# A change to a kernel

A Trainium2 kernel in Tile. Each change is traced through the code before it is run; then its result is given, and at the end why.

## The inputs

The reference program's inputs, by name, type and shape:

~~~text
L0_attn_x: float32 [16, 256, 128]
L0_attn_W_in: float32 [128, 256]
L0_attn_conv_x_w: float32 [4, 1, 128]
L0_attn_conv_x_b: float32 [128]
L0_attn_conv_z_w: float32 [4, 1, 128]
L0_attn_conv_z_b: float32 [128]
L0_attn_W_xdbl: float32 [128, 96]
L0_attn_W_dt: float32 [64, 128]
L0_attn_inv_dt: float32 [128]
L0_attn_D: float32 [128]
L0_attn_W_out: float32 [256, 128]
L0_attn_b_out: float32 [128]
L0_ffn_Wqkv: float32 [6, 128, 3072]
L0_ffn_q_scale: float32 [6, 64]
L0_ffn_k_scale: float32 [6, 64]
L0_ffn_Wo: float32 [6, 1024, 128]
L0_ffn_ln_g: float32 [6, 128]
L0_ffn_ln_b: float32 [6, 128]
L0_ffn_W1: float32 [6, 128, 682]
L0_ffn_b1: float32 [6, 682]
L0_ffn_W2: float32 [6, 341, 128]
L0_ffn_b2: float32 [6, 128]
~~~

## The kernel

This version passes the check below. Lines that stand in the diff are not repeated here, as marked.

~~~python
from contextlib import ExitStack
import concourse.bass as bass
import concourse.tile as tile
from concourse import mybir
from concourse._compat import with_exitstack
# ... lines 6 to 11 stand in the diff
B, L, DM = 16, 256, 128
NT = B * L
DEPTH = 6
H, DH, W = 16, 64, 32
NP = H // 2
DI = 341
CH = [(0, 128), (128, 128), (256, DI - 256)]
NS, DTR = 16, 64
# ... lines 20 to 25 stand in the diff
    PSUM = bass.MemoryType.PSUM
    const = ctx.enter_context(tc.tile_pool(name="const", bufs=1))
    wts = ctx.enter_context(tc.tile_pool(name="wts", bufs=1))
# ... lines 29 to 56 stand in the diff
    rot = const.tile([128, NB, 4, DH], FP, name="rot")
    nc.gpsimd.dma_start(out=rot, in_=a["rot"])
    lnp = const.tile([128, 2, DEPTH], FP, name="lnp")
    nc.gpsimd.dma_start(out=lnp, in_=a["ln"])
    b1 = const.tile([128, DEPTH, 6], FP, name="b1")
    nc.gpsimd.dma_start(out=b1, in_=a["b1"])
    b2 = const.tile([128, DEPTH], FP, name="b2")
    nc.gpsimd.dma_start(out=b2, in_=a["b2"])
    w_in = const.tile([128, 2 * DM], FP, name="w_in")
    nc.gpsimd.dma_start(out=w_in, in_=a["W_in"])
    w_xd = const.tile([128, DTR + 2 * NS], FP, name="w_xd")
    nc.gpsimd.dma_start(out=w_xd, in_=a["W_xdbl"])
    w_dt = const.tile([DTR, DM], FP, name="w_dt")
    nc.gpsimd.dma_start(out=w_dt, in_=a["W_dt"])
    w_out = const.tile([128, 2, DM], FP, name="w_out")
    nc.gpsimd.dma_start(out=w_out, in_=a["W_out"].rearrange("(c p) m -> p c m", p=128))
    mp = const.tile([128, 13], FP, name="mp")
    nc.gpsimd.dma_start(out=mp, in_=a["mp"])
    wqkv_of, wo_of, ffw_of, tab_of = {}, {}, {}, {}
    def load_wqkv(layer, i):
        w = wts.tile([128, H * DH], FP, name=f"wqkv{i}")
# ... lines 78 to 84 stand in the diff
        w1 = wts.tile([128, 2 * DI], FP, name="w1")
        nc.sync.dma_start(out=w1, in_=a["W1"][layer])
        w2 = wts.tile([128, 3, DM], FP, name="w2")
        for c, (c0, n) in enumerate(CH):
            nc.sync.dma_start(out=w2[0:n, c, :], in_=a["W2"][layer, c0 : c0 + n, :])
        ffw_of[layer] = w1, w2
    def load_tab(layer):
        qks = wts.tile([128, 4 * DH], FP, name="qks", bufs=2)
        nc.gpsimd.dma_start(out=qks, in_=a["qks"][layer].partition_broadcast(128))
        tab = wts.tile([128, NB, 4 * DH], FP, name="tab", bufs=2)
        nc.vector.tensor_tensor(
            tab,
            rot.rearrange("p n f d -> p n (f d)"),
            qks.unsqueeze(1).to_broadcast([128, NB, 4 * DH]),
# ... lines 99 to 238 stand in the diff
        w1, w2 = ffw_of[layer]
        pt = bank("pt1")
        for i in range(4):
            c0 = (i % NB) * 128
# ... lines 243 to 253 stand in the diff
        nc.scalar.activation(
            xn, pt, AF.Identity,
            bias=lnp[:, 1, layer : layer + 1], scale=lnp[:, 0, layer : layer + 1],
# ... lines 257 to 265 stand in the diff
                    w1[:, i * DI + c0 : i * DI + c0 + n],
                    xn,
                    start=True,
                    stop=True,
                )
            gl = ff.tile([128, G], FP, name="gl", bufs=2)
            nc.scalar.activation(
                gl[0:n], ph[0:n, G : 2 * G], AF.Gelu, bias=b1[0:n, layer, 3 + c : 4 + c]
            )
            nc.vector.scalar_tensor_tensor(
                u[0:n, c, :],
                ph[0:n, 0:G],
                b1[0:n, layer, c : c + 1],
                gl[0:n],
                ALU.add,
                ALU.mult,
            )
        yield
        yield
        po = bank("po")
        for c, (c0, n) in enumerate(CH):
            nc.tensor.matmul(po, w2[0:n, c, :], u[0:n, c, :], start=(c == 0), stop=(c == 2))
        for hh, o in halves:
            res = xT[hh, 2 * g : 2 * g + 2, o : o + L]
            nc.vector.scalar_tensor_tensor(
                res,
                po[hh].rearrange("p (s t) -> p s t", s=2),
                b2[hh, layer : layer + 1],
                res,
                ALU.add,
                ALU.add,
            )
        if layer == DEPTH - 1:
            ending.append(g)
# ... lines 300 to 310 stand in the diff
            nc.tensor.transpose(pt[:, cc], sg[:, cc], ident)
        nc.vector.tensor_tensor(xr, pt.rearrange("p (n d) -> p n d", n=4), xr, ALU.add)
# ... lines 313 to 321 stand in the diff
        nc.gpsimd.memset(t[:, :, 0:W], 0.0)
    def product(n, i, pq):
        b = blocks[n]
# ... lines 325 to 332 stand in the diff
            cc = slice(c * 512, (c + 1) * 512)
# ... lines 334 to 343 stand in the diff
        tab = tab_of[b["layer"]]
        cos = tab[:, blk, 2 * i * DH : (2 * i + 1) * DH]
        sin = tab[:, blk, (2 * i + 1) * DH : (2 * i + 2) * DH]
        t1 = p.tile([128, 1024], FP, name="t1", bufs=4)
        nc.vector.tensor_tensor(
            t1.rearrange("p (h d) -> p h d", h=H),
            pq.rearrange("p (h d) -> p h d", h=H),
# ... lines 351 to 357 stand in the diff
            sin.rearrange("p (f d) -> p f d", f=2)
            .unsqueeze(1)
            .to_broadcast([128, H, 2, DH // 2]),
            ALU.mult,
        )
        nc.gpsimd.tensor_tensor(t1, t1, t2, ALU.add)
        b.setdefault("qk", []).append(t1)
# ... lines 365 to 374 stand in the diff
        v2 = v2s[blk]
        for r in range(2):
            o = r * 64
            if blk:
                before = vts[blk - 1].rearrange("p r c d -> p r (c d)")
                nc.sync.dma_start(out=v2[o : o + W, 0, :], in_=before[96:128, r, :])
            nc.sync.dma_start(out=v2[o + W : o + 64, 0, :], in_=vt[0:W, r, :])
            for j in range(1, 4):
# ... lines 383 to 405 stand in the diff
            nc.tensor.transpose(pt[:, cc], of[:, cc], ident)
        nc.scalar.copy(to, pt.rearrange("p (c t) -> p c t", c=NP))
    def turn(n):
        b = blocks[n]
# ... lines 410 to 432 stand in the diff
                k0 = blk * 128 + j * W
                for r in range(2):
                    rr = slice(r * 64, (r + 1) * 64)
                    nc.tensor.matmul(
                        sc4[jj, r, c, :],
                        qT[rr, c, jj],
                        kT[rr, c, k0 : k0 + 64],
                        start=False,
                        stop=True,
                        skip_group_check=True,
                    )
        top = p.tile([128, 2, NP], FP, name="top", bufs=2)
        nc.vector.tensor_reduce(
            top.rearrange("p r c -> p (r c)"),
            pscore.rearrange("p (h k) -> p h k", h=H),
# ... lines 448 to 506 stand in the diff
            nc.tensor.matmul(
                pw[:, 0:128],
                wo[:, c, :],
                b["oT"][:, c, :],
                start=(c == 0),
                stop=(c == NP - 1),
            )
        t0 = b["blk"] * 128
        for hh, o in halves:
# ... lines 516 to 522 stand in the diff
                next(feeds[0])
            except StopIteration:
# ... lines 525 to 530 stand in the diff
            if 0 <= n + 3 <= 5:
                first_norm(n + 5)
# ... lines 533 to 538 stand in the diff
            do(project, 3, 0)
# ... lines 540 to 555 stand in the diff
            if n >= 0 and n % 4 == 3:
                feeds.append(feed_forward(n // BL, n % BL // 4))
        for _ in scan:
            pass
        while feeds:
            feed()
        for g in ending:
            end(g)
def _constants():
    import numpy as np
    f = np.float32
# ... lines 567 to 573 stand in the diff
    freqs = t[:, None] * inv_freq[None, :]
    freqs = np.concatenate([freqs, freqs], -1)
    base = (half + f(0.4 * DH)) / f(1.4 * DH)
    power = (t - f(L // 2)) / f(W // 2)
    scale = base[None, :] ** power[:, None]
    scale = np.concatenate([scale, scale], -1)
    cos, sin = np.cos(freqs), np.sin(freqs)
    sin = np.concatenate([-sin[:, : DH // 2], sin[:, DH // 2 :]], -1)
    inv = f(1) / scale
    inv = f(8) * inv
    rot = np.stack([cos * scale, sin * scale, cos * inv, sin * inv], 1).astype(f)
    rot = rot.reshape(NB, 128, 4, DH).transpose(1, 0, 2, 3)
    return np.ascontiguousarray(mask), np.ascontiguousarray(rot)
def _laid_out(i):
    import numpy as np
    def n(name):
        return np.asarray(i[name])
    mask, rot = _constants()
    qs, ks = n("L0_ffn_q_scale"), n("L0_ffn_k_scale")
    def halves_swapped(s):
        return np.concatenate([s[:, DH // 2 :], s[:, : DH // 2]], -1)
    b1 = np.zeros((128, DEPTH, 6), np.float32)
    for part in range(2):
        for c, (c0, m) in enumerate(CH):
            at = part * DI + c0
            b1[:m, :, 3 * part + c] = n("L0_ffn_b1")[:, at : at + m].T
    mp = [n("L0_attn_conv_x_w")[:, 0, :].T, n("L0_attn_conv_x_b")[:, None]]
    mp += [n("L0_attn_conv_z_w")[:, 0, :].T, n("L0_attn_conv_z_b")[:, None]]
    mp += [n(f"L0_attn_{k}")[:, None] for k in ("inv_dt", "D", "b_out")]
    arrays = {
        "x": n("L0_attn_x").reshape(NT, DM),
        "W_in": n("L0_attn_W_in"),
        "W_xdbl": n("L0_attn_W_xdbl"),
        "W_dt": n("L0_attn_W_dt"),
        "W_out": n("L0_attn_W_out"),
        "mp": np.concatenate(mp, 1),
        "Wqkv": n("L0_ffn_Wqkv"),
        "Wo": n("L0_ffn_Wo"),
        "W1": n("L0_ffn_W1"),
        "W2": n("L0_ffn_W2"),
        "qks": np.concatenate([qs, halves_swapped(qs), ks, halves_swapped(ks)], 1),
        "ln": np.stack([n("L0_ffn_ln_g").T, n("L0_ffn_ln_b").T], 1),
        "b1": b1,
        "b2": n("L0_ffn_b2").T,
        "mask": mask,
        "rot": rot,
    }
    return {k: np.ascontiguousarray(v) for k, v in arrays.items()}
def kernel(**inputs):
    import concourse.bacc as bacc
    from concourse.bass_utils import run_bass_kernel_spmd as run
    nc = bacc.Bacc("TRN2", target_bir_lowering=False, num_devices=1)
    arrays = _laid_out(inputs)
    aps = {
        k: nc.dram_tensor(f"in_{k}", v.shape, mybir.dt.from_np(v.dtype), kind="ExternalInput").ap()
        for k, v in arrays.items()
    }
    out = nc.dram_tensor("out", (NT, DM), FP, kind="ExternalOutput").ap()
    with tile.TileContext(nc) as tc:
        tile_kernel(tc, aps, out)
    r = run(nc, [{f"in_{k}": v for k, v in arrays.items()}], core_ids=[0])
    return r.results[0]["out"].reshape(B, L, DM)
~~~

## The check

Each version is built for the chip and then run in the instruction-level simulator with its race detector on. The run must end, and the outputs must be finite and agree with the reference within bounds. A version can fail by a data race, a semaphore race, a deadlock, NaN or inf, wrong values, a read of memory that it has not written, or a refusal by the build. The simulator fills memory that was never written with NaN and refuses most reads of bytes that still belong to an earlier tile. Tile gives a tile its slot at its first write; tiles of one tag take their slots in the order in which the code first writes them, while other ready work may be reordered; a deadlock over slots is found when the kernel is built.

## Change 1, to the kernel above

~~~diff
--- before.py
+++ after.py
@@ -6,6 +6,7 @@
 from concourse.masks import make_identity
 FP = mybir.dt.float32
 BF = mybir.dt.bfloat16
+I32 = mybir.dt.int32
 AF = mybir.ActivationFunctionType
 ALU = mybir.AluOpType
 AX = mybir.AxisListType
@@ -20,6 +21,7 @@
 G = 512
 NG = NT // G
 NB = L // 128
+VW = DH + 1
 @with_exitstack
 def tile_kernel(ctx: ExitStack, tc: tile.TileContext, a, out):
     nc = tc.nc
@@ -29,28 +31,25 @@
     p = ctx.enter_context(tc.tile_pool(name="at", bufs=1))
     ff = ctx.enter_context(tc.tile_pool(name="ff", bufs=1))
     mb = ctx.enter_context(tc.tile_pool(name="mb", bufs=1))
-    psx = ctx.enter_context(tc.tile_pool(name="psx", bufs=2, space=PSUM))
-    psy = ctx.enter_context(tc.tile_pool(name="psy", bufs=1, space=PSUM))
+    far = ctx.enter_context(tc.tile_pool(name="far", bufs=2, space=bass.MemoryType.DRAM))
+    pst = ctx.enter_context(tc.tile_pool(name="pst", bufs=1, space=PSUM))
     psz = ctx.enter_context(tc.tile_pool(name="psz", bufs=2, space=PSUM))
-    def two_x(name):
-        return psx.tile([128, 1024], FP, name=name, tag="x")
-    def two_y(name):
-        return psy.tile([128, 1024], FP, name=name, tag="y")
+    def pair(name, which):
+        return pst.tile([128, 1024], FP, name=name, tag=which)
     def bank(name):
         return psz.tile([128, G], FP, name=name, tag="z")
     xT = const.tile([128, B, L + 1], FP, name="xT")
     nc.gpsimd.memset(xT[64:128, :, 0:1], 0.0)
     halves = ((slice(0, 64), 0), (slice(64, 128), 1))
-    sT = const.tile([128, NT], FP, name="sT")
     x_rows = a["x"].rearrange("(n p) d -> p n d", p=128)
     out_rows = out.rearrange("(n p) d -> p n d", p=128)
     ident = const.tile([128, 128], FP, name="ident")
     make_identity(nc, ident)
-    mhalf = const.tile([128, 2 * H], FP, name="mhalf")
+    mhalf = const.tile([128, 4], FP, name="mhalf")
     nc.gpsimd.memset(mhalf, -0.5)
-    mask_f = p.tile([128, 2, 64], FP, name="mask_f")
+    mask_f = p.tile([128, 3, 64], FP, name="mask_f")
     nc.gpsimd.dma_start(out=mask_f, in_=a["mask"])
-    mask = const.tile([128, 2, 64], BF, name="mask")
+    mask = const.tile([128, 3, 64], BF, name="mask")
     nc.vector.tensor_copy(mask, mask_f)
     ident_h = const.tile([128, 128], BF, name="ident_h")
     nc.vector.tensor_copy(ident_h, ident)
@@ -78,7 +77,7 @@
         nc.sync.dma_start(out=w, in_=a["Wqkv"][layer, :, i * 1024 : (i + 1) * 1024])
         wqkv_of[layer, i] = w
     def load_wo(layer):
-        wo = wts.tile([128, NP, DM], FP, name="wo")
+        wo = wts.tile([128, NP, DM], FP, name="wo", bufs=2)
         nc.sync.dma_start(out=wo, in_=a["Wo"][layer].rearrange("(c p) m -> p c m", p=128))
         wo_of[layer] = wo
     def load_ffn_weights(layer):
@@ -99,140 +98,169 @@
             ALU.mult,
         )
         tab_of[layer] = tab
-    def row_stats(pool, xt):
-        mv = pool.tile([128, 4, 2], FP, name="mv", bufs=2)
-        for i in range(4):
+    def bn_rows(pool, mv, xt, which):
+        for i in which:
             st = pool.tile([128, 6], FP, name="st", bufs=2)
             nc.vector.bn_stats(st, xt[:, i, :])
             nc.vector.bn_aggr(mv[:, i, :], st)
+    def row_rstd(pool, mv):
         rstd = pool.tile([128, 4], FP, name="rstd", bufs=2)
         nc.vector.tensor_scalar_add(rstd, mv[:, :, 1], 1e-5)
-        nc.gpsimd.tensor_tensor(rstd, rstd, mhalf[:, 0:4], ALU.pow)
-        return mv, rstd
-    def row_norm(xt, mv, rstd, name):
-        normed(xt, mv, rstd)
-        return turned(xt, name)
-    def normed(xt, mv, rstd):
+        nc.gpsimd.tensor_tensor(rstd, rstd, mhalf, ALU.pow)
+        return rstd
+    def row_stats(pool, xt):
+        mv = pool.tile([128, 4, 2], FP, name="mv", bufs=2)
+        bn_rows(pool, mv, xt, range(4))
+        return mv, row_rstd(pool, mv)
+    def normed(pool, to, xt, mv, rstd):
+        shift = pool.tile([128, 4], FP, name="shift", bufs=2)
+        nc.vector.scalar_tensor_tensor(shift, mv[:, :, 0], -1.0, rstd, ALU.mult, ALU.mult)
         for i in range(4):
-            nc.vector.tensor_scalar(
-                xt[:, i, :], xt[:, i, :], mv[:, i, 0:1], rstd[:, i : i + 1],
-                ALU.subtract, ALU.mult,
+            nc.scalar.activation(
+                to[:, i, :], xt[:, i, :], AF.Identity,
+                bias=shift[:, i : i + 1], scale=rstd[:, i : i + 1],
             )
     def turned(xt, name):
         pt = bank(name)
         for i in range(4):
             nc.tensor.transpose(pt[:, i * 128 : (i + 1) * 128], xt[:, i, :], ident)
         return pt
-    def load_rows(pool, g, name):
-        xt = pool.tile([128, 4, DM], FP, name=name)
+    def load_rows(pool, g, name, tag=None):
+        xt = pool.tile([128, 4, DM], FP, name=name, tag=tag or name)
         nc.sync.dma_start(out=xt, in_=x_rows[:, 4 * g : 4 * g + 4, :])
         return xt
     def first_norm(g):
         xt = load_rows(ff, g, "xt")
-        pt = row_norm(xt, *row_stats(ff, xt), "pt1")
+        normed(ff, xt, xt, *row_stats(ff, xt))
+        pt = turned(xt, "pt1")
         for hh, o in halves:
             nc.scalar.copy(
                 xT[hh, 2 * g : 2 * g + 2, o : o + L], pt[hh].rearrange("p (s t) -> p s t", s=2)
             )
-    def scan_branch():
-        for g in range(NG):
-            xt = load_rows(mb, g, "xt_")
+    s_of = {}
+    def before_scan(g, to):
+        xt = load_rows(mb, g, "xt_", "pad")
+        yield
+        mv = mb.tile([128, 4, 2], FP, name="mv", bufs=2)
+        bn_rows(mb, mv, xt, range(2))
+        yield
+        bn_rows(mb, mv, xt, range(2, 4))
+        stats = mv, row_rstd(mb, mv)
+        yield
+        normed(mb, xt, xt, *stats)
+        yield
+        pt = turned(xt, "pt1")
+        xg = mb.tile([128, G], FP, name="xg", tag="q")
+        nc.scalar.copy(xg, pt)
+        yield
+        cvs = []
+        for half in range(2):
+            pz = bank("pz")
+            nc.tensor.matmul(
+                pz, w_in[:, half * 128 : (half + 1) * 128], xg, start=True, stop=True
+            )
+            pad = mb.tile([128, 2, L + 3], FP, name="pad", tag="pad")
+            nc.gpsimd.memset(pad[:, :, 0:1], 0.0)
+            nc.gpsimd.memset(pad[:, :, L + 1 : L + 3], 0.0)
+            nc.scalar.copy(pad[:, :, 1 : L + 1], pz.rearrange("p (s t) -> p s t", s=2))
             yield
-            stats = row_stats(mb, xt)
-            yield
-            pt = row_norm(xt, *stats, "pt1")
-            xg = mb.tile([128, G], FP, name="xg")
-            nc.scalar.copy(xg, pt)
-            yield
-            cvs = []
-            for half in range(2):
-                pz = bank("pz")
-                nc.tensor.matmul(
-                    pz, w_in[:, half * 128 : (half + 1) * 128], xg, start=True, stop=True
-                )
-                pad = mb.tile([128, 2, L + 3], FP, name="pad")
-                nc.gpsimd.memset(pad[:, :, 0:1], 0.0)
-                nc.gpsimd.memset(pad[:, :, L + 1 : L + 3], 0.0)
-                nc.scalar.copy(pad[:, :, 1 : L + 1], pz.rearrange("p (s t) -> p s t", s=2))
-                cv = mb.tile([128, 2, L], FP, name=f"cv{half}")
-                k0 = 5 * half
-                nc.vector.tensor_scalar(
-                    cv, pad[:, :, 0:L], mp[:, k0 : k0 + 1], mp[:, k0 + 4 : k0 + 5],
+            cv = mb.tile([128, 2, L], FP, name=f"cv{half}")
+            k0 = 5 * half
+            nc.vector.tensor_scalar(
+                cv, pad[:, :, 0:L], mp[:, k0 : k0 + 1], mp[:, k0 + 4 : k0 + 5],
+                ALU.mult, ALU.add,
+            )
+            for k in range(1, 4):
+                nc.vector.scalar_tensor_tensor(
+                    cv, pad[:, :, k : k + L], mp[:, k0 + k : k0 + k + 1], cv,
                     ALU.mult, ALU.add,
                 )
-                for k in range(1, 4):
-                    nc.vector.scalar_tensor_tensor(
-                        cv, pad[:, :, k : k + L], mp[:, k0 + k : k0 + k + 1], cv,
-                        ALU.mult, ALU.add,
-                    )
-                cvs.append(cv.rearrange("p s t -> p (s t)"))
+                if k == 1:
+                    yield
+            cvs.append(cv.rearrange("p s t -> p (s t)"))
+            yield
+        for cv in cvs:
+            nc.scalar.activation(cv, cv, AF.Silu)
+        u, z = cvs
+        to["z"] = far.tile([128, G], FP, name="z")
+        nc.sync.dma_start(out=to["z"], in_=z)
+        yield
+        pl = bank("pl")
+        nc.tensor.matmul(pl[0 : DTR + 2 * NS], w_xd, u, start=True, stop=True)
+        low = mb.tile([DTR + 2 * NS, G], FP, name="low", tag="w")
+        nc.scalar.copy(low, pl[0 : DTR + 2 * NS])
+        rows = to["rows"] = far.tile([2, NS, G], FP, name="rows")
+        nc.sync.dma_start(
+            out=rows.rearrange("r n t -> (r n) t"), in_=low[DTR : DTR + 2 * NS]
+        )
+        yield
+        pd = bank("pd")
+        nc.tensor.matmul(pd, w_dt, low[0:DTR], start=True, stop=True)
+        delta = v = mb.tile([128, G], FP, name="v", bufs=2)
+        nc.vector.tensor_scalar(v, pd, mp[:, 10:11], mp[:, 10:11], ALU.add, ALU.add)
+        e = mb.tile([128, G], FP, name="e")
+        nc.scalar.activation(e, v, AF.Abs)
+        nc.scalar.activation(e, e, AF.Exp, scale=-1.0)
+        yield
+        w = mb.tile([128, G], FP, name="w", tag="w")
+        nc.vector.tensor_scalar_add(w, e, 2.0)
+        nc.vector.reciprocal(w[:, 0:L], w[:, 0:L])
+        yield
+        nc.vector.reciprocal(w[:, L:G], w[:, L:G])
+        nc.gpsimd.tensor_tensor(w, w, e, ALU.mult)
+        w2_ = e
+        nc.gpsimd.tensor_tensor(w2_, w, w, ALU.mult)
+        yield
+        q = mb.tile([128, G], FP, name="q", tag="q")
+        nc.vector.tensor_scalar_mul(q, w2_, 1.0 / 17.0)
+        for k in range(7, 0, -1):
+            nc.vector.scalar_tensor_tensor(q, q, 1.0 / (2 * k + 1), w2_, ALU.add, ALU.mult)
+            if k in (5, 3):
                 yield
-            for cv in cvs:
-                nc.scalar.activation(cv, cv, AF.Silu)
-            u, z = cvs
+        yield
+        nc.vector.scalar_tensor_tensor(q, q, 1.0, w, ALU.add, ALU.mult)
+        nc.vector.tensor_scalar_max(v, v, 0.0)
+        nc.vector.scalar_tensor_tensor(delta, q, 2.0, v, ALU.mult, ALU.add)
+        yield
+        du = mb.tile([128, G], FP, name="du", bufs=2)
+        nc.vector.tensor_tensor(du, delta, u, ALU.mult)
+        nc.gpsimd.memset(delta[:, L : L + 1], 1e30)
+        y = mb.tile([128, G], FP, name="y", bufs=2)
+        nc.vector.tensor_scalar_mul(y, u, mp[:, 11:12])
+        to.update(delta=delta, du=du, y=y)
+        yield
+    def states(g, of):
+        rows, delta, du, y = of["rows"], of["delta"], of["du"], of["y"]
+        bc, dA, hs = {}, {}, {}
+        for n in range(-2, NS + 1):
+            if n + 2 < NS:
+                bc[n + 2] = mb.tile([128, 2, G], FP, name="bc", bufs=3)
+                nc.sync.dma_start(out=bc[n + 2], in_=rows[:, n + 2, :].partition_broadcast(128))
+            if 0 <= n - 1:
+                nc.gpsimd.tensor_tensor(hs[n - 1], bc[n - 1][:, 1, :], hs[n - 1], ALU.mult)
+                nc.gpsimd.tensor_tensor(y, y, hs[n - 1], ALU.add)
+            if 0 <= n < NS:
+                hs[n] = mb.tile([128, G], FP, name="hs", bufs=2)
+                nc.vector.tensor_tensor_scan(
+                    hs[n], dA[n], bc[n][:, 0, :], 0.0, ALU.mult, ALU.add
+                )
+            if 0 <= n + 1 < NS:
+                dA[n + 1] = mb.tile([128, G], FP, name="dA", bufs=2)
+                nc.scalar.activation(dA[n + 1], delta, AF.Exp, scale=-float(n + 2))
+                nc.gpsimd.tensor_tensor(
+                    bc[n + 1][:, 0, :], bc[n + 1][:, 0, :], du, ALU.mult
+                )
+            if n == NS - 1:
+                z = of["zt"] = mb.tile([128, G], FP, name="z", tag="pad")
+                nc.sync.dma_start(out=z, in_=of["z"])
             yield
-            pl = bank("pl")
-            nc.tensor.matmul(pl[0:DTR], w_xd[:, 0:DTR], u, start=True, stop=True)
-            low = mb.tile([DTR, G], FP, name="w")
-            nc.scalar.copy(low, pl[0:DTR])
-            yield
-            pd = bank("pd")
-            nc.tensor.matmul(pd, w_dt, low, start=True, stop=True)
-            delta = v = mb.tile([128, G], FP, name="v")
-            nc.vector.tensor_scalar(v, pd, mp[:, 10:11], mp[:, 10:11], ALU.add, ALU.add)
-            e = mb.tile([128, G], FP, name="e")
-            nc.scalar.activation(e, v, AF.Abs)
-            nc.scalar.activation(e, e, AF.Exp, scale=-1.0)
-            yield
-            w = mb.tile([128, G], FP, name="w")
-            nc.vector.tensor_scalar_add(w, e, 2.0)
-            nc.vector.reciprocal(w, w)
-            yield
-            nc.gpsimd.tensor_tensor(w, w, e, ALU.mult)
-            w2_ = e
-            nc.gpsimd.tensor_tensor(w2_, w, w, ALU.mult)
-            yield
-            q = mb.tile([128, G], FP, name="q")
-            nc.vector.tensor_scalar_mul(q, w2_, 1.0 / 17.0)
-            for k in range(7, 0, -1):
-                nc.vector.scalar_tensor_tensor(
-                    q, q, 1.0 / (2 * k + 1), w2_, ALU.add, ALU.mult
-                )
-                if k == 4:
-                    yield
-            yield
-            nc.vector.scalar_tensor_tensor(q, q, 1.0, w, ALU.add, ALU.mult)
-            nc.vector.tensor_scalar_max(v, v, 0.0)
-            nc.vector.scalar_tensor_tensor(delta, q, 2.0, v, ALU.mult, ALU.add)
-            du = mb.tile([128, G], FP, name="du")
-            nc.vector.tensor_tensor(du, delta, u, ALU.mult)
-            nc.gpsimd.memset(delta[:, L : L + 1], 1e30)
-            y = mb.tile([128, G], FP, name="xg")
-            nc.vector.tensor_scalar_mul(y, u, mp[:, 11:12])
-            yield
-            for n in range(NS):
-                pb, pc = bank("pb"), bank("pc")
-                for to, col in ((pb, DTR + n), (pc, DTR + NS + n)):
-                    nc.tensor.matmul(
-                        to, w_xd[:, col : col + 1].to_broadcast([128, 128]), u,
-                        start=True, stop=True,
-                    )
-                dA = mb.tile([128, G], FP, name="dA", bufs=2)
-                nc.scalar.activation(dA, delta, AF.Exp, scale=-float(n + 1))
-                dBu = mb.tile([128, G], FP, name="dBu")
-                nc.vector.tensor_tensor(dBu, pb, du, ALU.mult)
-                hs = mb.tile([128, G], FP, name="hs", bufs=2)
-                nc.vector.tensor_tensor_scan(hs, dA, dBu, 0.0, ALU.mult, ALU.add)
-                nc.vector.tensor_tensor(hs, pc, hs, ALU.mult)
-                nc.gpsimd.tensor_tensor(y, y, hs, ALU.add)
-                yield
-            po = bank("po")
-            nc.tensor.matmul(po, w_out[:, 0, :], y, start=True, stop=False)
-            nc.tensor.matmul(po, w_out[:, 1, :], z, start=False, stop=True)
-            nc.scalar.activation(
-                sT[:, g * G : (g + 1) * G], po, AF.Identity, bias=mp[:, 12:13]
-            )
-            yield
+        po = bank("po")
+        nc.tensor.matmul(po, w_out[:, 0, :], y, start=True, stop=False)
+        nc.tensor.matmul(po, w_out[:, 1, :], of["zt"], start=False, stop=True)
+        nc.scalar.activation(y, po, AF.Identity, bias=mp[:, 12:13])
+        s_of[g] = far.tile([128, G], FP, name="s", bufs=NG)
+        nc.sync.dma_start(out=s_of[g], in_=y)
+        yield
     def feed_forward(layer, g):
         if g == 0:
             load_ffn_weights(layer)
@@ -243,11 +271,12 @@
             nc.tensor.transpose(
                 pt[:, i * 128 : (i + 1) * 128], xT[:, 2 * g + i // NB, c0 : c0 + 128], ident
             )
+        pt = pt.rearrange("p (n d) -> p n d", n=4)
+        stats = row_stats(ff, pt)
+        yield
         xt = ff.tile([128, 4, DM], FP, name="xt")
-        nc.scalar.copy(xt, pt.rearrange("p (n d) -> p n d", n=4))
-        stats = row_stats(ff, xt)
-        yield
-        normed(xt, *stats)
+        normed(ff, xt, pt, *stats)
+        yield
         yield
         pt = turned(xt, "pt1")
         xn = ff.tile([128, G], FP, name="xn")
@@ -257,9 +286,10 @@
         )
         yield
         yield
+        yield
         u = ff.tile([128, 3, G], FP, name="u")
         for c, (c0, n) in enumerate(CH):
-            ph = two_y("ph") if c == 1 else two_x("ph")
+            ph = pair("ph", "cab"[c])
             for i in range(2):
                 nc.tensor.matmul(
                     ph[0:n, i * G : (i + 1) * G],
@@ -300,11 +330,13 @@
         yield
     def end(g):
         xr = load_rows(ff, g, "xr")
+        sT = ff.tile([128, G], FP, name="sT")
+        nc.sync.dma_start(out=sT, in_=s_of[g])
         sg = ff.tile([128, 2, L], FP, name="xn")
         for hh, o in halves:
             nc.scalar.activation(sg[hh], xT[hh, 2 * g : 2 * g + 2, o : o + L], AF.Silu)
         sg = sg.rearrange("p s t -> p (s t)")
-        nc.vector.tensor_tensor(sg, sg, sT[:, g * G : (g + 1) * G], ALU.mult)
+        nc.vector.tensor_tensor(sg, sg, sT, ALU.mult)
         pt = bank("pt1")
         for i in range(4):
             cc = slice(i * 128, (i + 1) * 128)
@@ -313,9 +345,11 @@
         nc.sync.dma_start(out=out_rows[:, 4 * g : 4 * g + 4, :], in_=xr)
     BL = B * NB
     blocks = [dict(layer=n // BL, s=n % BL // NB, blk=n % NB) for n in range(DEPTH * BL)]
-    vts = [const.tile([128, 2, NP, DH], FP, name=f"vt{i}") for i in range(NB)]
-    v2s = [const.tile([128, 4, NP * DH], FP, name=f"v2{i}") for i in range(NB)]
+    vts = [const.tile([128, 2, NP, VW], FP, name=f"vt{i}") for i in range(NB)]
+    v2s = [const.tile([128, 4, NP * VW], FP, name=f"v2{i}") for i in range(NB)]
     kTs = [const.tile([128, NP, W + L], FP, name=f"kT{i}") for i in range(2)]
+    for t in vts:
+        nc.gpsimd.memset(t[:, :, :, DH : DH + 1], 1.0)
     for o in (0, 64):
         nc.gpsimd.memset(v2s[0][o : o + W, 0, :], 0.0)
     for t in kTs:
@@ -325,8 +359,6 @@
         layer, s, blk = b["layer"], b["s"], b["blk"]
         if n % BL == 0:
             load_wqkv(layer, i)
-            if i == 0:
-                load_tab(layer)
         wq = wqkv_of[layer, i]
         xb = xT[:, s, blk * 128 : (blk + 1) * 128]
         for c in range(2):
@@ -334,10 +366,10 @@
             nc.tensor.matmul(pq[:, cc], xb, wq[:, cc], start=True, stop=True)
         return pq
     def project(n, i):
-        pq = blocks[n]["pq"] = product(n, i, two_x("pq"))
+        pq = blocks[n]["pq"] = product(n, i, pair("pq", "b"))
         sq = p.tile([128, 1024], FP, name="sq", bufs=2)
         nc.scalar.activation(sq, pq, AF.Square)
-        blocks[n].setdefault("sq", []).append(sq)
+        blocks[n]["sq"] = sq
     def rotate(n, i):
         b = blocks[n]
         blk, pq = b["blk"], b["pq"]
@@ -351,7 +383,7 @@
             cos.unsqueeze(1).to_broadcast([128, H, DH]),
             ALU.mult,
         )
-        t2 = p.tile([128, 1024], FP, name="t2", bufs=2)
+        t2 = p.tile([128, 1024], FP, name="t2")
         nc.vector.tensor_tensor(
             t2.rearrange("p (h f d) -> p h f d", h=H, f=2),
             pq.rearrange("p (h f d) -> p h f d", h=H, f=2)[:, :, ::-1, :],
@@ -365,10 +397,10 @@
     def values(n):
         b = blocks[n]
         blk = b["blk"]
-        pq = product(n, 2, two_x("pq"))
+        pq = product(n, 2, pair("pq", "c"))
         vt = vts[blk]
         nc.scalar.copy(
-            vt.rearrange("p r c d -> p c r d"),
+            vt[:, :, :, 0:DH].rearrange("p r c d -> p c r d"),
             pq.rearrange("p (c r d) -> p c r d", c=NP, r=2),
         )
         vt = vt.rearrange("p r c d -> p r (c d)")
@@ -383,23 +415,39 @@
                 nc.sync.dma_start(
                     out=v2[o : o + 64, j, :], in_=vt[W * (j - 1) : W * (j + 1), r, :]
                 )
+    def lengths(n, i):
+        b = blocks[n]
+        if i == 0:
+            b["ss"] = p.tile([128, 2 * H], FP, name="ss", bufs=2)
+        nc.vector.tensor_reduce(
+            b["ss"][:, i * H : (i + 1) * H],
+            b["sq"].rearrange("p (h d) -> p h d", h=H),
+            AX.X,
+            ALU.add,
+        )
     def scale(n):
         b = blocks[n]
-        ss = p.tile([128, 2 * H], FP, name="ss", bufs=2)
+        ss = b["ss"]
+        nc.vector.tensor_scalar_max(ss, ss, 1e-24)
+        y = p.tile([128, 2 * H], FP, name="y", bufs=2)
+        yi = y.bitcast(I32)
+        nc.vector.tensor_scalar(yi, ss.bitcast(I32), 1, None, ALU.logical_shift_right)
+        nc.vector.tensor_scalar(yi, yi, -1.0, float(0x5F3759DF), ALU.mult, ALU.add)
+        nc.gpsimd.tensor_scalar(ss, ss, -0.5, None, ALU.mult)
+        t = p.tile([128, 2 * H], FP, name="t", bufs=2)
+        for _ in range(3):
+            nc.gpsimd.tensor_tensor(t, y, y, ALU.mult)
+            nc.gpsimd.tensor_tensor(t, t, ss, ALU.mult)
+            nc.gpsimd.tensor_scalar(t, t, 1.5, None, ALU.add)
+            nc.gpsimd.tensor_tensor(y, y, t, ALU.mult)
         for i in range(2):
-            nc.vector.tensor_reduce(
-                ss[:, i * H : (i + 1) * H],
-                b["sq"][i].rearrange("p (h d) -> p h d", h=H),
-                AX.X,
-                ALU.add,
-            )
-        rn = b["rn"] = p.tile([128, 2 * H], FP, name="rn", bufs=3)
-        nc.vector.tensor_scalar_max(ss, ss, 1e-24)
-        nc.gpsimd.tensor_tensor(rn, ss, mhalf, ALU.pow)
-        t3 = b["qk"][1].rearrange("p (h d) -> p h d", h=H)
-        nc.gpsimd.tensor_tensor(
-            t3, t3, rn[:, H : 2 * H].unsqueeze(2).to_broadcast([128, H, DH]), ALU.mult
-        )
+            t3 = b["qk"][i].rearrange("p (h d) -> p h d", h=H)
+            nc.gpsimd.tensor_tensor(
+                t3,
+                t3,
+                y[:, i * H : (i + 1) * H].unsqueeze(2).to_broadcast([128, H, DH]),
+                ALU.mult,
+            )
     def transposed(to, of, pt):
         for c in range(NP):
             cc = slice(c * 128, (c + 1) * 128)
@@ -410,23 +458,24 @@
         blk = b["blk"]
         kT = b["kT"] = kTs[b["s"] % 2]
         qT = b["qT"] = p.tile([128, NP, 128], FP, name="qT")
-        transposed(qT, b["qk"][0], two_y("pt"))
-        transposed(kT[:, :, W + blk * 128 : W + (blk + 1) * 128], b["qk"][1], two_x("pt"))
+        transposed(qT, b["qk"][0], pair("pt", "c"))
+        transposed(kT[:, :, W + blk * 128 : W + (blk + 1) * 128], b["qk"][1], pair("pt", "a"))
     def score(n):
         b = blocks[n]
         blk, qT, kT = b["blk"], b["qT"], b["kT"]
-        pscore = two_y("pscore")
-        sc4 = b["sc4"] = pscore.rearrange("p (r c k) -> p r c k", r=2, c=NP)
-        m = mask[:, 0 if blk == 0 else 1, :]
-        for r in range(2):
-            nc.tensor.matmul(
-                sc4[:, r],
-                ident_h,
-                m.unsqueeze(1).to_broadcast([128, NP, 64]),
-                start=True,
-                stop=False,
-                skip_group_check=True,
-            )
+        pscore = pair("pscore", "c")
+        sc4 = pscore.rearrange("p (r c k) -> p r c k", r=2, c=NP)
+        for j in range(4):
+            for r in range(2):
+                jj, ii = slice(j * W, (j + 1) * W), slice((j + r) % 4 * W, ((j + r) % 4 + 1) * W)
+                nc.tensor.matmul(
+                    sc4[jj, r],
+                    ident_h[ii, ii],
+                    mask[ii, r if blk == 0 else 2, :].unsqueeze(1).to_broadcast([W, NP, 64]),
+                    start=True,
+                    stop=False,
+                    skip_group_check=True,
+                )
         for c in range(NP):
             for j in range(4):
                 jj = slice(j * W, (j + 1) * W)
@@ -448,59 +497,60 @@
             AX.X,
             ALU.max,
         )
-        nb = b["nb"] = p.tile([128, 2, NP], FP, name="nb", bufs=2)
-        nc.vector.scalar_tensor_tensor(
-            nb, top, -1.0, b["rn"][:, 0:H].rearrange("p (c r) -> p r c", r=2),
-            ALU.mult, ALU.mult,
+        at = b["at"] = p.tile([128, 1024], FP, name="at")
+        nc.vector.tensor_tensor(
+            at.rearrange("p (c r k) -> p r c k", c=NP, r=2),
+            sc4,
+            top.unsqueeze(3).to_broadcast([128, 2, NP, 64]),
+            ALU.subtract,
         )
     def soften(n):
-        b = blocks[n]
-        at = b["at"] = p.tile([128, 1024], FP, name="at")
-        den = p.tile([128, 2, NP], FP, name="den", bufs=2)
-        for h in range(H):
-            c, r = h // 2, h % 2
-            nc.scalar.activation(
-                at[:, h * 64 : (h + 1) * 64], b["sc4"][:, r, c, :], AF.Exp,
-                bias=b["nb"][:, r, c : c + 1], scale=b["rn"][:, h : h + 1],
-                accum_out=den[:, r, c : c + 1],
-            )
-        b["den"] = p.tile([128, 2, NP], FP, name="rden", bufs=2)
-        nc.vector.reciprocal(b["den"], den)
+        at = blocks[n]["at"]
+        nc.scalar.activation(at, at, AF.Exp)
     def turn_weights(n):
         b = blocks[n]
         b["aT"] = p.tile([128, NP, 128], FP, name="aT")
-        transposed(b["aT"], b["at"], two_x("pt"))
+        transposed(b["aT"], b["at"], pair("pt", "a"))
     def attend(n):
         b = blocks[n]
         aT, v2 = b["aT"], v2s[b["blk"]]
-        o = b["o"] = p.tile([128, 1024], FP, name="o")
-        pav = two_x("pav").rearrange("p (r c d) -> p r c d", r=2, c=NP)
-        for c in range(NP):
+        b["pav"] = pair("pav", "a").rearrange("p (r x) -> p r x", r=2)[:, :, 0 : 7 * VW]
+        b["pav"] = b["pav"].rearrange("p r (c d) -> p r c d", c=7)
+        b["pav7"] = [bank("pav7") for r in range(2)]
+        for c in (7, 0, 1, 2, 3, 4, 5, 6):
             for j in range(4):
                 jj = slice(j * W, (j + 1) * W)
                 for r in range(2):
                     rr = slice(r * 64, (r + 1) * 64)
                     nc.tensor.matmul(
-                        pav[jj, r, c, :],
+                        b["pav7"][r][jj, 0:VW] if c == 7 else b["pav"][jj, r, c, :],
                         aT[rr, c, jj],
-                        v2[rr, j, c * DH : (c + 1) * DH],
+                        v2[rr, j, c * VW : (c + 1) * VW],
                         start=True,
                         stop=True,
                     )
+    def divide(n):
+        b = blocks[n]
+        o = b["o"] = p.tile([128, 1024], FP, name="o")
+        o4 = o.rearrange("p (c r d) -> p r c d", c=NP, r=2)
+        den = p.tile([128, 2, NP], FP, name="den", bufs=2)
+        for r in range(2):
+            last = b["pav7"][r]
+            nc.vector.reciprocal(den[:, r, 7:8], last[:, DH : DH + 1])
+            nc.scalar.activation(o4[:, r, 7, :], last[:, 0:DH], AF.Copy, scale=den[:, r, 7:8])
+        nc.vector.reciprocal(den[:, :, 0:7].unsqueeze(3), b["pav"][:, :, :, DH : DH + 1])
         nc.vector.tensor_tensor(
-            o.rearrange("p (c r d) -> p r c d", c=NP, r=2),
-            pav,
-            b["den"].unsqueeze(3).to_broadcast([128, 2, NP, DH]),
+            o4[:, :, 0:7, :],
+            b["pav"][:, :, :, 0:DH],
+            den[:, :, 0:7].unsqueeze(3).to_broadcast([128, 2, 7, DH]),
             ALU.mult,
         )
     def turn_out(n):
         b = blocks[n]
         b["oT"] = p.tile([128, NP, 128], FP, name="oT")
-        transposed(b["oT"], b["o"], two_y("pt"))
+        transposed(b["oT"], b["o"], pair("pt", "a"))
     def close(n):
         b = blocks[n]
-        if n % BL == 0:
-            load_wo(b["layer"])
         wo = wo_of[b["layer"]]
         pw = bank("pw")
         for c in range(NP):
@@ -516,7 +566,19 @@
             res = xT[hh, b["s"], t0 + o : t0 + o + 128]
             nc.vector.tensor_tensor(res, pw[hh, 0:128], res, ALU.add)
         blocks[n] = None
-    scan, feeds, ending = scan_branch(), [], []
+    feeds, ending = [], []
+    def branch():
+        to = {}
+        for _ in before_scan(0, to):
+            yield
+        for g in range(NG):
+            of, to = to, {}
+            two = [states(g, of), before_scan(g + 1, to) if g + 1 < NG else iter(())]
+            for _ in range(21):
+                for one in two:
+                    next(one, None)
+                    yield
+    scan = branch()
     def feed():
         if feeds:
             try:
@@ -525,6 +587,8 @@
                 feeds.pop(0)
     last = DEPTH * BL - 1
     with tc.manual_schedule():
+        load_tab(0)
+        load_wo(0)
         for g in range(2):
             first_norm(g)
         for n in range(-3, last + 1):
@@ -533,6 +597,11 @@
             def do(step, ahead, *args):
                 if 0 <= n + ahead <= last:
                     step(n + ahead, *args)
+            if n % BL == BL // 2 and n // BL + 1 < DEPTH:
+                load_tab(n // BL + 1)
+                load_wo(n // BL + 1)
+            feed()
+            do(lengths, 2, 1)
             do(scale, 2)
             do(turn_weights, 0)
             do(score, 1)
@@ -540,16 +609,17 @@
             do(soften, 1)
             do(rotate, 3, 0)
             do(attend, 0)
+            do(divide, 0)
+            do(lengths, 3, 0)
+            do(values, 1)
             next(scan, None)
             feed()
             do(project, 3, 1)
             do(rotate, 3, 1)
             do(turn_out, 0)
-            do(values, 1)
             do(turn, 2)
             feed()
-            if n % 4 == 0:
-                next(scan, None)
+            next(scan, None)
             do(close, 0)
             if ending:
                 end(ending.pop(0))
@@ -567,7 +637,8 @@
     row, key = np.arange(128)[:, None] % W, np.arange(64)[None, :]
     seen = (key >= row) & (key <= row + W)
     first = seen & ((np.arange(128)[:, None] >= W) | (key >= W))
-    mask = np.where(np.stack([first, seen], 1), f(0), f(-1e30)).astype(f)
+    mask = np.stack([first, np.roll(first, W, 0), seen], 1)
+    mask = np.where(mask, f(0), f(-1e30)).astype(f)
     half = np.arange(0, DH, 2, dtype=f)
     inv_freq = f(1) / f(10000) ** (half / f(DH))
     t = np.arange(L, dtype=f)
~~~

### Trace

1. The diff in order.
- Names: `I32` and `VW = 65` are added.
- Pools: PSUM becomes tags a, b, c (one 2-bank tile each) plus `z` (two banks). A DRAM pool `far` is added. `sT` leaves const, and `mask` grows to three planes.
- Weights: `wo` gets two buffers.
- Norm and scan: `normed` moves to ScalarE. The scan splits into `before_scan` and `states`, with tags pad, q, w and `bc` (3 bufs).
- Feed: `feed_forward` keeps `pt` across a yield. `end` reloads `sT`.
- Attention: `vt`/`v2` gain a ones column, tables load early, and `lengths` splits out of `scale`, which gains an integer seed. Score masks become 32x32 tiles. Softmax drops its accumulator. `attend` and `divide` split and use `pav7`.
- Loop order and the host mask change.

2. PSUM space. Each `pair` is 1024 fp32 = 4096 bytes = 2 banks. Tags a, b and c take 6 banks and `z` takes 2, so 8 of 8 are used. This fits exactly.

3. SBUF. Gone or reduced: `sT` 16384, one `t2` 4096, `dBu` 2048, separate `xt_` 2048. Added: `bc` 3 x 4096 = 12288, second `wo` 4096, `ff` `sT` 2048, extra `v`, `du` and `y` about 6144, `v2s` and `vts` about 320. The two sides nearly cancel. The full total is not formed here.

4. Does `before_scan` finish within 21 nexts? Yields: 5 through `xg`, 3 per half (11), z store 12, rows 13, pd 14, reciprocals 15 and 16, k=5 and k=3 give 17 and 18, after the loop 19, delta 20, last 21. `to.update(delta=delta, du=du, y=y)` precedes yield 21, so the next `states` finds its keys. `states` yields 19 times in its loop (n=-2..16) and once after `po`, 20 in all.

5. Shared mb tags. `xt_` lives to next 5 and the pads to next 11. `z` is loaded at n=15, which is next 18, and read at next 20. The next `xt_` is next 1 of the following round. `xg` is read until the second `pz` at next 9, and `q` starts at 17. `low` is read at 14 and `w` starts at 15. `y(g+1)` starts at 21, after `y(g)` is closed at 20. DRAM `z(g+1)` is written while `z(g)` waits for its read: two live. `rows` is the same, and `s` has 8 tiles for 8 groups.

6. `bc` has 3 slots. At n=1, `bc[3]` is written by DMA in code before `hs[0]` is multiplied by `bc[0][:, 1, :]`. Slots hold bc[0], bc[1] and bc[2]. Does this close a cycle? The last read of bc[0] needs `hs[0]`, made by the scan from `dA[0]` and `bc[0]`, and nothing there needs bc[3]. Only the sync DMA waits for the slot, while the GpSimd multiply is ready work and may go. At n=13, bc[15] behaves the same; at n=14 no further load is made. It holds so long as other ready work may pass the waiting DMA. What `manual_schedule` fixes is not printed, so a risk of deadlock remains.

7. `z` banks. The first `feed()` of an iteration can start a group: `pt = bank("pt1")`, statistics, yield. `attend` then asks for both `pav7` banks, and `normed(ff, xt, pt, *stats)` is coded only in the next `feed()`. `pav7[1]` therefore waits for `pt`. The four activations reading `pt` depend on `shift`, `rstd` and the `xt` slot, whose previous reader is an earlier transpose. None depends on `pav7`. As in step 6, ready ScalarE work can run ahead; a strict order would block it behind `divide`'s activation. No data cycle exists.

8. Row tiles in `score`. Mask matmuls in order (row, column, bank): (0,0,0), (1,0,1), (1,1,0), (2,1,1), (2,2,0), (3,2,1), (3,3,0), (0,3,1). Can two row tiles write one bank together? The Trainium skill's page on PSUM names different row tiles in one bank as a collision. Each second write to a bank uses the row group of the matmul just before it, so it follows that one's stream, and matmuls complete in program order by the TensorE page. The first product uses rows 0:64 in bank 0 and follows row 0's mask (0,3,1). Afterwards bank r sees only rows r*64. The order keeps them apart.

9. Written bits. Each mask matmul has `start=True` over 512 columns of one quadrant and bank, once, so the later `start=False` products add. In block 0, r=1 reads `mask[ii, 1]` at ii=(j+1)%4, and `np.roll(first, W, 0)` puts row block j there. For j=3 it reads rows 0:32, which hold block 3. Correct.

10. Values. `vts` ones are set before the loop and the copy writes only 0:DH. DMAs carry all 520 columns. The zero part of `v2s[0]` spans all `NP * VW` columns, and its keys are masked to weight 0. `pav` is 7*65 = 455 columns per bank, and `pav7` takes head pair 7. No pav7 element is read past column 64.

11. `values(n+1)` now runs after `attend(n)` and `divide(n)`. It writes the other parity of `v2s`, last read by attend n-1, and vts[0] of block n is still intact when block n+1 has blk 1.

12. `lengths`. Block m gets `lengths(m, 0)` after project 0, before project 1 replaces `b["sq"]`; `lengths(m, 1)` comes next iteration, before `scale`. Both halves of `ss` are written. The shift is on int32 bits; the fp32 subtraction rounds the seed to at most about 64 units, and three Newton steps with `-0.5*ss` and 1.5 restore the reciprocal root. `ss` >= 1e-24 gives y about 1e12, finite. q and k are both scaled, so `sc4 - top` is a plain softmax argument with maximum 0 and the ones column gives its sum.

13. Tables. `load_tab(0)` and `load_wo(0)` precede use. At n%32 == 16 the next layer takes the second slot, the layer before last having finished. `delta[:, L]` is set to 1e30 after `du` reads it, giving dA 0. `s_of[7]` needs about 21+8*42 = 357 nexts at two per iteration, near n=175, ahead of the last `end`.

14. VectorE operands have at most one PSUM tensor: `sc4` with `top`, `pav` with `den`. GpSimd touches no PSUM.

15. Forecast: a pass is more likely. The riskiest new accesses are `bc[n + 2]` over three slots and `pt` held across `attend`. Their last readers depend on nothing that waits, which closes both if ready work may pass; otherwise the build would find a deadlock.

Verdict before the run: it passes the check (chance of passing: 70 in 100).

### Result

The version deadlocked.

~~~text
DeadlockException: Deadlock detected!
Tile pav7_1896 (needed by I-1898, InstMatmult from kernel.py::525) is waiting for a slot of tag 'z' of pool 'psz' (bufs=2); all of that tag's slots are held by pav7_1895, pt1_1753.
If the tiles on a line above must be live at the same time, raise bufs= for their tag or give some of them another tag.
  line 703, in kernel: with tile.TileContext(nc) as tc:
~~~

## Trying a fix

Step 7 found these slots: `pt1_1753` and `pav7_1895` hold both `z` banks, so `pav7_1896` at I-1898 waits. Program order puts `divide` before the `normed` that frees `pt`. The first `feed()` must not open `pt`; step 6's `bc` load also precedes its slot's last reader.

~~~diff
--- before.py
+++ after.py
@@ -234,10 +234,10 @@
         bc, dA, hs = {}, {}, {}
         for n in range(-2, NS + 1):
+            if 0 <= n - 1:
+                nc.gpsimd.tensor_tensor(hs[n - 1], bc[n - 1][:, 1, :], hs[n - 1], ALU.mult)
+                nc.gpsimd.tensor_tensor(y, y, hs[n - 1], ALU.add)
             if n + 2 < NS:
                 bc[n + 2] = mb.tile([128, 2, G], FP, name="bc", bufs=3)
                 nc.sync.dma_start(out=bc[n + 2], in_=rows[:, n + 2, :].partition_broadcast(128))
-            if 0 <= n - 1:
-                nc.gpsimd.tensor_tensor(hs[n - 1], bc[n - 1][:, 1, :], hs[n - 1], ALU.mult)
-                nc.gpsimd.tensor_tensor(y, y, hs[n - 1], ALU.add)
             if 0 <= n < NS:
                 hs[n] = mb.tile([128, G], FP, name="hs", bufs=2)
@@ -266,4 +266,5 @@
             load_ffn_weights(layer)
         w1, w2 = ffw_of[layer]
+        yield
         pt = bank("pt1")
         for i in range(4):
~~~

A group now opens `pt` in the second `feed()`, after `divide`, and `normed` reads it in the third, with no `z` request between. Each group takes 11 calls of the 12 in four iterations, so the phase holds. `ph` moves to a point where a, b and c are all free. `bc` now frees a slot before each load. No space is added. A later fault in the new scan or in the seed could still show, but a pass is likelier. Chance of passing: 76 in 100.

The patched version passed the check.

The run confirms that moving `pt` past `divide` cures the deadlock for the check; the patched version was not run on a chip. It gives up coding the statistics ahead of `attend`. The `bc` hunk was not tested alone and is unproven; "before each load" holds only for n = 1 to 13. "must not open `pt`" is too strong: dropping the yield between `row_stats` and `normed` would also remove the hold.

## Why change 1 failed

The rule comes from code and message together: under `tc.manual_schedule()`, a later ScalarE reader did not run ahead to free the slot. `divide`'s copy from `last[:, 0:DH]` is written before `normed`'s activations and needs the second `pav7`, so the wait is a ring. Before the change, `nc.scalar.copy(xt, pt...)` stood in the same step as `pt`, and `attend` took no `z` bank.

On a chip. The build stops while the instructions are being ordered, so no program exists and nothing reaches a chip.

The trace in hindsight. Step 7 found the exact pair and dismissed it: "ready ScalarE work can run ahead", "No data cycle exists". It even noted that a strict order would block the reader, but assumed the scheduler would move `normed` past `divide`. It also missed that the VectorE line that makes `shift` is written behind `divide`'s reciprocals, the second of which needs the second `pav7`. The loop stands inside `with tc.manual_schedule():`.

Step 6 set a similar condition for `bc`, but the case differs. The waiting load is on the sync queue and the freeing multiply is on GpSimd, with inputs that do not need that load; by these lines nothing has to pass anything on one engine. The patched version reorders them. Step 15 treated both cases as equal and closed them on the same unverified condition.

Step 8 inferred from a shared row group and from completion order that row tiles stay apart in a bank. The Trainium skill's PSUM page demands that different row tiles not access one bank at once; neither a shared row group, whose column tiles can overlap, nor completion order establishes this. Its premise also fails in its own list: in bank 1, (2,1,1) comes right after (1,1,0), which uses another row group, and so does each later mask write to bank 1. Not run on a chip; the patched version has the same lines.

Step 3 puts the growth of `v2s` and `vts` at about 320 bytes. The shapes give 256 and 128, so 384; this has no part in the failure.

To carry over. When a generator under `manual_schedule` holds a tile across a yield, write out the steps that run in between: count their tiles of the same tag against `bufs`, and check whether the holder's last reader, or an instruction that makes one of its inputs, stands on its own engine behind an instruction that needs the tile waiting for a slot.
